# A change to a kernel

A Trainium2 kernel in raw Bass. Each change is traced through the code before it is run; then its result is given, and at the end why.

## The inputs

The reference program's inputs, by name, type and shape:

~~~text
x: float32 [64, 128, 256]
adj: float32 [64, 128, 128]
L0_gnn_W_q: float32 [256, 256]
L0_gnn_b_q: float32 [256]
L0_gnn_W_k: float32 [256, 256]
L0_gnn_b_k: float32 [256]
L0_gnn_W_v: float32 [256, 256]
L0_gnn_b_v: float32 [256]
L0_gnn_w_g: float32 [512]
L0_gnn_b_g: float32 []
L1_gnn_Wq: float32 [256, 256]
L1_gnn_bq: float32 [256]
L1_gnn_Wk: float32 [256, 256]
L1_gnn_bk: float32 [256]
L1_gnn_Wc: float32 [256, 256]
L1_gnn_gamma: float32 [256]
L1_gnn_beta: float32 [256]
L2_gnn_fc_w: float32 [256, 256]
L2_gnn_fc_b: float32 [256]
L2_gnn_q_w: float32 [1, 256]
L2_gnn_q_b: float32 [1]
L2_gnn_k_w: float32 [1, 256]
L2_gnn_k_b: float32 [1]
L3_gnn_Wq: float32 [256, 256]
L3_gnn_bq: float32 [256]
L3_gnn_Wk: float32 [256, 256]
L3_gnn_bk: float32 [256]
L3_gnn_Wv: float32 [256, 256]
L3_gnn_bv: float32 [256]
L3_gnn_Wo: float32 [256, 256]
L3_gnn_bo: float32 [256]
L3_gnn_gamma: float32 [256]
L3_gnn_beta: float32 [256]
~~~

## The kernel

This version passes the check below. Parts that the changes do not touch are left out, as marked.

~~~python
# ... lines 1 to 3 stand in the diff
P = 128
D = 256
C = D // P
H = 8
R = 4
HD = D // H
G = 4
U = 2
BANK = 512
LN_EPS = 1e-5
LOG_EPS = 1e-9
ADJ_MIN = 1e-8
# ... lines 16 to 60 stand in the diff
               L3_Wq, L3_bq, L3_Wk, L3_bk, L3_Wv, L3_bv, L3_Wo, L3_bo, L3_gamma, L3_beta, out):
    fp32, fp32r = mybir.dt.float32, mybir.dt.float32r
    ALU, ACT, AX = mybir.AluOpType, mybir.ActivationFunctionType, mybir.AxisListType
    QUADS = x.shape[0] // G
# ... lines 65 to 67 left out
    with ctx:
        def sb(name, shape, dt=fp32):
            return ctx.enter_context(nc.sbuf_tensor(name, shape, dt))
        def sem(name):
# ... lines 72 to 103 stand in the diff
        b3o = sb("b3o", [P, D])
        g3, be3 = sb("g3", [P, D]), sb("be3", [P, D])
# ... lines 106 to 122 left out
        x_in = sb("x_in", [P, G, D])
# ... lines 124 to 136 stand in the diff
        far1, far2 = sb("far1", [P, G, P]), sb("far2", [P, G, P])
        x1r = sb("x1r", [P, G, D])
        tT = sb("tT", [P, C, G, P])
        y1 = sb("y1", [P, G, D + 1])
# ... lines 141 to 147 stand in the diff
        m2, s2, e2, p2, p2T = (sb(n, [P, G, P]) for n in ("m2", "s2", "e2", "p2", "p2T"))
        nm2, sum2, rs2 = sb("nm2", [P, G]), sb("sum2", [P, G]), sb("rs2", [P, G])
# ... lines 150 to 165 stand in the diff
                                            for k in ("lnv", "rsta", "rstb", "rstc", "rstd", "nmr"))
        eps_col = sb("eps_col", [P, 1])
        weights_in = sem("weights_in")
        ident_done = sem("ident_done")
        const_done = sem("const_done")
        setup_full = sem("setup_full")
# ... lines 172 to 188 stand in the diff
        rst_done = {n: sem(f"rst_done{n}") for n in "13"}
        norm_done = {n: sem(f"norm_done{n}") for n in "13"}
        zn_done = {n: sem(f"zn_done{n}") for n in "13"}
        chain = {n: sem(f"dve_chain{n}") for n in "ABC"}
        act_chain = {n: sem(f"act_chain{n}") for n in "13"}
        pool_chain = sem("pool_chain")
        passed = sem("passed")
        out_ready = sem("out_ready")
# ... lines 197 to 203 stand in the diff
            emit(first)
            emit(second)
# ... lines 206 to 220 stand in the diff
        @block.sync
# ... lines 222 to 235 stand in the diff
                    need(eng, cols_done, q)
                    eng.dma_start(x_in[:, :, :], quad(graphs, q)).then_inc(x_loaded, 16)
                    eng.dma_start(adjA[:, :, :], quad(edges, q)).then_inc(adjA_loaded, 16)
                if "B" in step.stations:
# ... lines 240 to 252 stand in the diff
            eng.wait_ge(pool_chain, 1)
            eng.affine_select(out=ident[:, :], in_=ident[:, :], compare_op=ALU.not_equal, fill=1.0,
                              base=0, pattern=[[-1, P]], channel_multiplier=1).then_inc(ident_done, 1)
            def work(step):
                if "B" in step.stations:
                    q = step.quad["B"]
                    eng.wait_ge(edge_done, q + 1)
                    eng.sem_inc(passed, 1)
                    eng.tensor_scalar(far1[:, :, :], edge[:, :, :], -1.0, MASKED1, ALU.add, ALU.mult)\
                       .then_inc(far_done, 1)
                    eng.wait_ge(adjB_loaded, 16 * (q + 1))
                    eng.sem_inc(passed, 1)
                    eng.tensor_scalar(far2[:, :, :], adjB[:, :, :], -1.0, MASKED2, ALU.add, ALU.mult)\
                       .then_inc(far_done, 1)
                if "C" in step.stations:
                    q = step.quad["C"]
                    eng.wait_ge(zn_done["3"], q + 1)
                    need(eng, stored, 16 * q)
                    eng.tensor_tensor(o3[:, :, :], zn3[:, :, :], g3[:, :].unsqueeze(1).broadcast_to([P, G, D]),
                                      ALU.mult).then_inc(pool_chain, 1)
# ... lines 273 to 294 stand in the diff
                for g in range(G):
                    act(e[:, g, :], s[:, g, :], ACT.Exp, bias=nm[:, g:g + 1],
                        accum_out=sums[:, g:g + 1]).then_inc(exp_, 1)
            def norm(step, st, k, z, zn):
# ... lines 299 to 306 left out
                for g in range(G):
                    last = act(zn[:, g, :], z[:, g, :], ACT.Identity, bias=nmr[k][:, g:g + 1],
                               scale=rstd[k][:, g:g + 1])
                last.then_inc(zn_done[k], 1)
            flat = lambda t, c: t[:, c].rearrange("p g i -> p (g i)")
            def work(step):
# ... lines 313 to 319 stand in the diff
                                                     bias=eps_col[:, 0:1]))
                    elif s in ("a_Q0", "a_Q1"):
# ... lines 322 to 328 stand in the diff
                        take(step, s, lambda ps: act(x1r[:, U * c:U * c + U, :].rearrange("p g d -> p (g d)"), ps,
                                                     ACT.Copy))
                    elif s in ("b_t0", "b_t1"):
# ... lines 332 to 339 stand in the diff
                        take(step, s, lambda ps: act(p1T[:, :, :].rearrange("p g i -> p (g i)"), ps, ACT.Copy))
                    elif s == "b_ln1":
                        norm(step, "B", "1", z1, zn1)
# ... lines 343 to 349 left out
                    elif s == "b_P2T":
                        take(step, s, lambda ps: act(p2T[:, :, :].rearrange("p g i -> p (g i)"), ps, ACT.Copy))
                    elif s in ("c_Q0", "c_Q1"):
# ... lines 353 to 362 stand in the diff
        @block.vector
# ... lines 364 to 374 stand in the diff
            eng.tensor_scalar_mul(b0q_scaled[:, :], b0q[:, :], SCALE)
            eng.tensor_scalar_mul(b3q_scaled[:, :], b3q[:, :], SCALE)
            for n, name in enumerate(SETUP):
# ... lines 378 to 391 left out
                elif name == "cqk2":
                    ins = eng.tensor_tensor(cqk2[:, :], ps[:, 0:2], qkb2[:, :], ALU.add)
                elif name == "b3o":
                    ins = eng.tensor_tensor(b3o[:, :], ps[:, 0:D], b3o[:, :], ALU.add)
                ins.then_inc(setup_out, 1)
            def work(step):
                links = {st: 0 for st in step.stations}
                def link(st, ins):
                    links[st] += 1
                    ins.then_inc(chain[st], 1)
                    eng.wait_ge(chain[st], LINKS[st] * step.quad[st] + links[st])
                def begin(job):
# ... lines 404 to 441 stand in the diff
                    for g in range(G):
                        ins = eng.bn_stats(stats[k][:, g, :], z[:, g, :])
                    link(st, ins)
                    eng.sem_inc(passed, 1)
# ... lines 446 to 459 left out
                for s in step.order:
# ... lines 461 to 466 left out
                    elif s == "a_cols":
                        b, n = step.turn("a_V3")
                        eng.wait_ge(taken[b], n)
                        eng.tensor_scalar(ac[:, :, 0], v0[:, :, D], b0g[:, 0:1], None, ALU.add)
# ... lines 471 to 491 stand in the diff
                        link("B", eng.tensor_scalar(rr1[:, :], y1[:, :, D], r1[:, 0:1], None, ALU.add))
                        eng.wait_ge(far_done, 2 * step.quad["B"] + 2)
                        b, n, ps = begin(s)
                        for g in range(G):
                            ins = eng.scalar_tensor_tensor(out=s1[:, g, :], in0=ps[:, g * P:(g + 1) * P],
# ... lines 497 to 501 left out
                    elif s == "b_soft1":
                        eng.wait_ge(exp1, G * (step.quad["B"] + 1))
                        link("B", eng.reciprocal(rs1[:, :], sum1[:, :]))
                        for g in range(G):
                            ins = eng.scalar_tensor_tensor(out=p1[:, g, :], in0=e1[:, g, :], scalar=rs1[:, g:g + 1],
                                                           in1=edge[:, g, :], op0=ALU.mult, op1=ALU.mult)
                        ins.then_inc(p1_done, 1)
                    elif s in ("b_ctx0", "b_ctx1"):
# ... lines 510 to 517 stand in the diff
                    elif s == "b_ln1":
                        for b, n in step.turns(("b_ctx0", "b_ctx1")):
                            eng.wait_ge(taken[b], n)
# ... lines 521 to 527 left out
                    elif s == "b_kb":
                        b, n, ps = begin(s)
                        eng.wait_ge(qk_done, step.quad["B"] + 1)
                        for g in range(G):
                            ins = eng.scalar_tensor_tensor(out=m2[:, g, :], in0=ps[:, g * P:(g + 1) * P],
# ... lines 533 to 536 left out
                        link("B", eng.scalar_tensor_tensor(out=s2[:, :, :], in0=m2[:, :, :], scalar=LEAK,
                                                           in1=m2[:, :, :], op0=ALU.mult, op1=ALU.max))
# ... lines 539 to 544 left out
                    elif s in ("b_o0", "b_o1"):
                        b, n, ps = begin(s)
                        eng.scalar_tensor_tensor(out=x3T[:, c].rearrange("p g i -> p (g i)"), in0=ps,
                                                 scalar=b2[:, c:c + 1],
                                                 in1=x2T[:, c].rearrange("p g i -> p (g i)"),
                                                 op0=ALU.add, op1=ALU.add).then_inc(taken[b], 1)
                    elif s == "c_AT":
# ... lines 552 to 568 stand in the diff
                    elif s == "c_ln3":
                        for b, n in step.turns(("c_O0", "c_O1")):
                            eng.wait_ge(taken[b], n)
# ... lines 572 to 575 left out
        def _(eng):
            mm = eng.matmul
# ... lines 578 to 580 left out
            for n, name in enumerate(SETUP):
# ... lines 582 to 585 left out
                for k in range(C):
                    part = slice(k * P, (k + 1) * P)
                    two = dict(start=k == 0, stop=k == C - 1)
                    if name[:-1] in transposed:
                        last = eng.transpose(ps[:, part], transposed[name[:-1]][0][:, k, c * P:(c + 1) * P], ident[:, :])
# ... lines 591 to 596 left out
                    elif name == "b3o":
                        last = mm(ps[:, 0:D], b3v[:, k:k + 1].broadcast_to([P, P]), W3oT[:, k, :], **two)
                if name in ("u1", "v1", "qk2"):
                    w, b, width = {"u1": (W1kT, b1q, 1), "v1": (W1qT, b1k, 1), "qk2": (W2, qk2, 2)}[name]
                    for c in range(C):
                        for k in range(C):
                            rhs = b[:, k, :] if width == 2 else b[:, k:k + 1]
                            last = mm(ps[:, c * width:(c + 1) * width], w[:, k, c * P:(c + 1) * P], rhs,
# ... lines 605 to 607 left out
            def work(step):
                def begin(job, *inputs):
                    b, n = step.turn(job)
                    need(eng, taken[b], n - 1)
                    for other, m in step.turns(inputs):
                        if other != b:
                            eng.wait_ge(taken[other], m)
                    return b, general[b]
                def ready(*jobs):
                    for b, n in step.turns(jobs):
                        eng.wait_ge(taken[b], n)
# ... lines 619 to 625 stand in the diff
                    for k in range(C):
                        last = mm(ps, w[:, k, c * P:(c + 1) * P], src[:, k].rearrange("p g i -> p (g i)"),
                                  start=k == 0, stop=k == C - 1)
                    last.then_inc(full[b], 1)
                def project(job, src, graphs, w, width, *inputs):
                    b, ps = begin(job, *inputs)
                    for n, g in enumerate(graphs):
                        for k in range(C):
# ... lines 634 to 694 stand in the diff
                    chunk = slice(c * P, (c + 1) * P)
# ... lines 696 to 702 left out
                    elif s in ("a_Q0", "a_Q1", "a_K0", "a_K1"):
                        project_T(s, W0q if s[2] == "Q" else W0k, c, xT, "a_xT0", "a_xT1")
                    elif s[:3] == "a_V":
                        project(s, xT, [c], W0v, D + 2)
# ... lines 707 to 728 stand in the diff
                    elif s[:3] == "b_y":
                        project(s, x1T, [c], W1c, D + 1)
                    elif s == "b_S":
                        b, ps = begin(s, "b_t0", "b_t1")
                        for g in range(G):
                            for k in range(C):
                                last = mm(ps[:, g * P:(g + 1) * P], tT[:, k, g, :], x1T[:, k, g, :],
# ... lines 736 to 740 left out
                    elif s in ("b_ctx0", "b_ctx1"):
                        b, ps = begin(s, "b_PT", f"b_y{U * c + 1}")
                        for g in range(U):
                            last = mm(ps[:, g * D:(g + 1) * D], p1T[:, U * c + g, :], y1[:, U * c + g, 0:D],
# ... lines 745 to 754 left out
                    elif s == "b_P2T":
                        eng.wait_ge(p2_done, qB + 1)
                        turn_in(s, [p2[:, g, :] for g in range(G)])
                    elif s in ("b_o0", "b_o1"):
                        b, ps = begin(s, "b_P2T")
                        for g in range(G):
# ... lines 761 to 776 stand in the diff
        'L1_gnn_gamma', 'L1_gnn_beta', 'L2_gnn_fc_w', 'L2_gnn_fc_b', 'L2_gnn_q_w', 'L2_gnn_q_b',
        'L2_gnn_k_w', 'L2_gnn_k_b', 'L3_gnn_Wq', 'L3_gnn_bq', 'L3_gnn_Wk', 'L3_gnn_bk', 'L3_gnn_Wv',
        'L3_gnn_bv', 'L3_gnn_Wo', 'L3_gnn_bo', 'L3_gnn_gamma', 'L3_gnn_beta']
def kernel(**inputs):
# ... lines 781 to 791 left out
    shape = _np.asarray(inputs["x"]).shape
# ... lines 793 to 796 left out
~~~

## The check

Each version is built for the chip and then run in the instruction-level simulator with its race detector on. The run must end, and the outputs must be finite and agree with the reference within bounds. A version can fail by a data race, a semaphore race, a deadlock, NaN or inf, wrong values, a read of memory that it has not written, or a refusal by the build. The simulator fills memory that was never written with NaN and refuses most reads of bytes that still belong to an earlier tile.

## Change 1, to the kernel above

~~~diff
--- before.py
+++ after.py
@@ -1,3 +1,4 @@
+import re
 from contextlib import ExitStack
 import concourse.bass as bass
 from concourse import mybir
@@ -16,45 +17,68 @@
 MASKED1 = 1e18
 MASKED2 = 1e9
 LEAK = 0.01
-ORDER = [
-    "a_xT0", "a_xT1", "a_AT", "b_mask", "a_Q0", "a_K0", "a_Q1", "a_K1", "b_xr0", "b_xr1",
-    "a_V0", "a_V1", "a_V2", "a_V3", "a_cols", "b_t0", "b_t1", "a_rows0", "a_rows1",
-    "A0_scores", "b_y0", "b_y1", "b_y2", "b_y3", "A0_shift", "b_S",
-    "c_AT", "c_Q0", "c_K0", "c_Q1", "c_K1", "C0_scores", "b_soft1",
-    "c_V0", "c_V1", "C0_shift", "A0_out", "b_PT", "A1_scores", "b_ctx0", "b_ctx1", "b_ln1",
-    "c_xr0", "c_xr1", "A1_shift", "C0_out", "b_xT0", "b_xT1", "C1_scores",
-    "b_f0", "b_f1", "b_f2", "b_f3", "b_qk", "C1_shift", "A1_out", "b_kb", "b_soft2", "c_O0",
-    "C1_out", "b_P2T", "c_O1", "c_ln3", "b_o0", "b_o1",
-]
-NO_BANK = ("scores", "shift", "mask", "cols", "soft1", "soft2", "ln1", "ln3", "qk")
-def jobs_of(step):
-    if step.endswith("_out"):
-        return [step[:2] + "_av", step[:2] + "_sum"]
-    return [] if step.endswith(NO_BANK) else [step]
+TILES = G * C
+def tile_slots(station, work):
+    order = []
+    for n in range(TILES):
+        before, after = work.get(n, ((), ()))
+        order += [f"{station}_score{n}"]
+        if n % C == 0 and n:
+            order += [f"{station}_out{n // C - 1}"]
+        order += [*before, f"{station}_shift{n}", *after, f"{station}_turn{n}"]
+    return order
+ORDER = (
+    ["a_xT0", "a_xT1"]
+    + tile_slots("C", {
+        0: (["b_mask", "a_Q0"], ["b_xr0", "b_xr1"]),
+        1: (["b_t0"], ["b_t1"]),
+        2: (["b_y0"], ["b_y1", "b_y2"]),
+        3: (["b_y3"], ["b_S"]),
+        4: (["b_soft1", "b_PT"], ["a_K0"]),
+        5: (["b_ctx0"], ["b_ctx1", "b_ln1"]),
+        6: (["a_V0"], ["a_V1", "a_AT"]),
+        7: (["a_V2", "a_V3"], ["a_cols", "a_Q1"]),
+    })
+    + ["a_rows0", "a_rows1", "C_out3", "b_xT0", "b_xT1"]
+    + tile_slots("A", {
+        0: (["a_K1"], ["b_f0"]),
+        1: (["b_f1"], ["b_f2", "b_f3"]),
+        2: (["b_qk", "b_kb"], ["c_O0"]),
+        3: (["b_soft2", "b_P2T"], ["b_o0", "b_o1"]),
+        4: (["c_O1", "c_ln3"], ["c_Q0"]),
+        5: (["c_K0"], ["c_V0"]),
+        6: (["c_Q1"], ["c_AT"]),
+        7: (["c_K1"], ["c_V1"]),
+    })
+    + ["c_xr0", "c_xr1", "A_out3"]
+)
+NO_BANK = re.compile(r"[AC]_(score|shift|turn)|b_mask|a_cols|b_soft|b_ln|c_ln|b_qk")
+BANKS = 4
+STATION = {"c_Q": "B", "c_K": "B", "c_V": "B", "c_A": "B", "c_x": "B"}
 class Step:
     def __init__(self, stations, t, before):
         self.stations = stations
-        self.order = [s for s in ORDER if s[0].upper() in stations]
+        self.order = [s for s in ORDER if STATION.get(s[:3], s[0].upper()) in stations]
         self.quad = {"A": t, "B": t - 1, "C": t - 2}
-        jobs = [j for s in self.order for j in jobs_of(s)]
-        self.units = [s[:2] for s in self.order if s.endswith("_scores")]
-        self.place = {j: (n % 2, n // 2 + 1) for n, j in enumerate(jobs)}
-        self.banks = ((len(jobs) + 1) // 2, len(jobs) // 2)
+        jobs = [s for s in self.order if not NO_BANK.match(s)]
+        self.tiled = [s[0] for s in self.order if s.endswith("_score0")]
+        self.place = {j: (n % BANKS, n // BANKS + 1) for n, j in enumerate(jobs)}
+        self.jobs = [len(range(b, len(jobs), BANKS)) for b in range(BANKS)]
         self.before = before
     def after(self, steps=1):
-        return (self.before[0] + steps * self.banks[0], self.before[1] + steps * self.banks[1],
-                self.before[2] + steps * len(self.units))
+        jobs, tiles = self.before
+        return ([n + steps * m for n, m in zip(jobs, self.jobs)], tiles + steps * TILES * len(self.tiled))
     def turn(self, job):
         bank, n = self.place[job]
-        return bank, self.before[bank] + n
+        return bank, self.before[0][bank] + n
     def turns(self, jobs):
         last = {}
         for job in jobs:
             bank, n = self.place[job]
             last[bank] = max(n, last.get(bank, 0))
-        return [(bank, self.before[bank] + n) for bank, n in last.items()]
-    def unit(self, u):
-        return self.before[2] + self.units.index(u)
+        return [(bank, self.before[0][bank] + n) for bank, n in last.items()]
+    def tile(self, station, n):
+        return self.before[1] + TILES * self.tiled.index(station) + n
 def gnn_kernel(nc, x, adj, L0_W_q, L0_b_q, L0_W_k, L0_b_k, L0_W_v, L0_b_v, L0_w_g, L0_b_g,
                L1_Wq, L1_bq, L1_Wk, L1_bk, L1_Wc, L1_gamma, L1_beta,
                L2_fc_w, L2_fc_b, L2_q_w, L2_q_b, L2_k_w, L2_k_b,
@@ -72,32 +96,33 @@
             return ctx.enter_context(nc.semaphore(name))
         psum = ctx.enter_context(nc.psum_tensor("psum", [P, 8 * BANK], fp32))
         bank = lambda n: psum[:, n * BANK:(n + 1) * BANK]
-        scores = [bank(r).rearrange("p (g c j) -> p g c j", g=U, c=C) for r in range(R)]
-        turned = [bank(4 + b).rearrange("p (r i) -> p r i", r=R) for b in range(2)]
-        general = [bank(6), bank(7)]
+        scores = [bank(n).rearrange("p (r j) -> p r j", r=R) for n in range(2)]
+        turned = [bank(2 + n).rearrange("p (r i) -> p r i", r=R) for n in range(2)]
+        general = [bank(4 + n) for n in range(BANKS)]
         ident = sb("ident", [P, P])
         ident_r = sb("ident_r", [P, P], fp32r)
         ones = sb("ones", [P, HD])
         as_rows = lambda w: w.rearrange("(c p) n -> p c n", p=P)
         as_cols = lambda b: b.rearrange("(c p) -> p c", p=P)
         spread = lambda b: b.rearrange("(a n) -> a n", a=1).broadcast_to([P, b.shape[0]])
+        z1, zn1, z3, zn3, o3 = (sb(n, [P, G, D]) for n in ("z1", "zn1", "z3", "zn3", "o3"))
+        raw = lambda t, n: t[:, C * n:C * (n + 1), :]
         W0q, W0k = sb("W0q", [P, C, D]), sb("W0k", [P, C, D])
         W0v = sb("W0v", [P, C, D + 2])
         b0q, b0k, b0v, b0g = sb("b0q", [P, C]), sb("b0k", [P, C]), sb("b0v", [P, C]), sb("b0g", [P, 1])
         b0q_scaled = sb("b0q_scaled", [P, C])
-        W1q, W1k = sb("W1q", [P, C, D]), sb("W1k", [P, C, D])
-        W1qT, W1kT = sb("W1qT", [P, C, D]), sb("W1kT", [P, C, D])
+        W1q, W1k, W1qT, W1kT = raw(z3, 0), raw(z3, 1), raw(zn1, 0), raw(zn1, 1)
         W1qk = sb("W1qk", [P, C, D])
         W1c = sb("W1c", [P, C, D + 1])
         b1q, b1k = sb("b1q", [P, C]), sb("b1k", [P, C])
         u1 = sb("u1", [P, C])
         r1 = sb("r1", [P, 1])
         g1, be1 = sb("g1", [P, C]), sb("be1", [P, C])
-        W2 = sb("W2", [P, C, D])
+        W2 = raw(zn3, 0)
         W2T = sb("W2T", [P, C, D + 2])
         b2, qk2 = sb("b2", [P, C]), sb("qk2", [P, C, 2])
         qkb2, cqk2 = sb("qkb2", [P, 2]), sb("cqk2", [P, 2])
-        W3q, W3k, W3v, W3o = (sb(f"W3{n}", [P, C, D]) for n in "qkvo")
+        W3q, W3k, W3v, W3o = raw(zn3, 1), raw(o3, 0), raw(o3, 1), raw(z1, 0)
         W3qT, W3kT, W3vT, W3oT = (sb(f"W3{n}T", [P, C, D]) for n in "qkvo")
         b3q, b3k, b3v = sb("b3q", [P, C]), sb("b3k", [P, C]), sb("b3v", [P, C])
         b3q_scaled = sb("b3q_scaled", [P, C])
@@ -124,13 +149,14 @@
         adjA = sb("adjA", [P, G, P])
         xT = sb("xT", [P, C, G, P])
         wT0 = sb("wT0", [P, G, P])
-        qT0, kT0 = sb("qT0", [P, C, G, P]), sb("kT0", [P, C, G, P])
+        qT0 = sb("qT0", [P, C, G, P])
+        kD0 = sb("kD0", [P, C, G, R, P])
         v0 = sb("v0", [P, G, D + 2])
         ac = sb("ac", [P, G, 2])
         ac_hi = sb("ac_hi", [P, G, 2], fp32r)
         ac_lo = sb("ac_lo", [P, G, 2])
-        cols = [sb("cols_i", [P, G, R, HD]), sb("cols_j", [P, G, R, HD])]
-        rows = [sb("rows_i", [P, G, P], fp32r), sb("rows_j", [P, G, P], fp32r)]
+        cols = [sb("cols_i", [P, G, 4]), sb("cols_j", [P, G, 4])]
+        rows = [sb("rows_i", [4, G, P], fp32r), sb("rows_j", [4, G, P], fp32r)]
         x1T = sb("x1T", [P, C, G, P])
         adjB = sb("adjB", [P, G, P])
         edge = sb("edge", [P, G, P])
@@ -141,7 +167,6 @@
         rr1 = sb("rr1", [P, G])
         s1, e1, p1, p1T = (sb(n, [P, G, P]) for n in ("s1", "e1", "p1", "p1T"))
         nm1, sum1, rs1 = sb("nm1", [P, G]), sb("sum1", [P, G]), sb("rs1", [P, G])
-        z1, zn1 = sb("z1", [P, G, D]), sb("zn1", [P, G, D])
         x2T = sb("x2T", [P, C, G, P])
         f2 = sb("f2", [P, G, D + 2])
         qk = sb("qk", [P, G, 2])
@@ -150,16 +175,15 @@
         x3T = sb("x3T", [P, C, G, P])
         adjC = sb("adjC", [P, G, P])
         wT3 = sb("wT3", [P, G, P])
-        qT3, kT3 = sb("qT3", [P, C, G, P]), sb("kT3", [P, C, G, P])
+        qT3, kD3 = sb("qT3", [P, C, G, P]), sb("kD3", [P, C, G, R, P])
         v3 = sb("v3", [P, G, D])
         x3r = sb("x3r", [P, G, D])
         oT = sb("oT", [P, C, G, P])
-        z3, zn3, o3 = sb("z3", [P, G, D]), sb("zn3", [P, G, D]), sb("o3", [P, G, D])
-        negmax = sb("negmax", [P, R, U * C], fp32r)
-        expS = [sb(f"expS{n}", [P, R, U, C, P]) for n in range(2)]
-        pT = sb("pT", [P, R, U * C, P])
-        rinv = sb("rinv", [P, BANK])
-        onorm = sb("onorm", [P, U, C, P])
+        negmax = sb("negmax", [P, 2, R], fp32r)
+        expS = sb("expS", [P, 2, R, P])
+        pT = sb("pT", [P, R, 2 * C, P])
+        rinv = sb("rinv", [P, C, P])
+        onorm = sb("onorm", [P, C, P])
         stats = {n: sb(f"stats{n}", [P, G, 6]) for n in "13"}
         mv = {n: sb(f"mv{n}", [P, G, 2]) for n in "13"}
         lnv, rst0, rst1, rst2, rstd, nmr = ({n: sb(f"{k}{n}", [P, G]) for n in "13"}
@@ -172,17 +196,20 @@
         setup_out = sem("setup_out")
         x_loaded, adjA_loaded, adjB_loaded, adjC_loaded = (sem(n) for n in ("x_in_s", "adjA_s", "adjB_s", "adjC_s"))
         stored = sem("stored")
-        full = [sem("full0"), sem("full1")]
-        taken = [sem("taken0"), sem("taken1")]
+        full = [sem(f"full{b}") for b in range(BANKS)]
+        taken = [sem(f"taken{b}") for b in range(BANKS)]
         scored = sem("scored")
         negmaxed = sem("negmaxed")
         shifted = sem("shifted")
         exped = sem("exped")
-        t_full = [sem("t_full0"), sem("t_full1")]
-        t_taken = [sem("t_taken0"), sem("t_taken1")]
+        t_full = sem("t_full")
+        t_taken = sem("t_taken")
         cols_done = sem("cols_done")
         x1_done = sem("x1_done")
         edge_done, far_done = sem("edge_done"), sem("far_done")
+        x3r_done = sem("x3r_done")
+        proj3_done = sem("proj3_done")
+        wT3_done = sem("wT3_done")
         negmax1, exp1, p1_done = sem("negmax1"), sem("exp1"), sem("p1_done")
         negmax2, exp2, p2_done, qk_done = sem("negmax2"), sem("exp2"), sem("p2_done"), sem("qk_done")
         var_done = {n: sem(f"var_done{n}") for n in "13"}
@@ -197,7 +224,7 @@
         def need(eng, s, v):
             if not (isinstance(v, int) and v <= 0):
                 eng.wait_ge(s, v)
-        first = Step("A", 0, (0, 0, 0))
+        first = Step("A", 0, ([0] * BANKS, 0))
         second = Step("AB", 1, first.after())
         STEADY = QUADS - 2
         def steps(eng, emit):
@@ -206,15 +233,15 @@
             base = second.after()
             probe = Step("ABC", 2, base)
             with eng.Fori(0, STEADY) as n:
-                before = tuple(b + n * (a - b) for b, a in zip(base, probe.after()))
-                emit(Step("ABC", n + 2, before))
+                jobs = [b + n * m for b, m in zip(base[0], probe.jobs)]
+                emit(Step("ABC", n + 2, (jobs, base[1] + n * TILES * len(probe.tiled))))
             late = Step("BC", QUADS, probe.after(STEADY))
             emit(late)
             emit(Step("C", QUADS + 1, late.after()))
         SETUP = ["W1qT0", "W1qT1", "W1kT0", "W1kT1", "W2T0", "W2T1", "W3qT0", "W3qT1", "W3kT0", "W3kT1",
                  "W3vT0", "W3vT1", "W3oT0", "W3oT1", "W1qk0", "W1qk1", "u1", "v1", "r1", "qk2", "cqk2", "b3o"]
         after_setup = len(SETUP)
-        LINKS = {"A": 2, "B": 9, "C": 5}
+        LINKS = {"A": 2 + G, "B": 9, "C": 5 + G}
         transposed = {"W1qT": (W1q, W1qT), "W1kT": (W1k, W1kT), "W2T": (W2, W2T), "W3qT": (W3q, W3qT),
                       "W3kT": (W3k, W3kT), "W3vT": (W3v, W3vT), "W3oT": (W3o, W3oT)}
         block = ctx.enter_context(nc.Block())
@@ -222,14 +249,10 @@
         def _(eng):
             graphs = x.rearrange("b p d -> p b d")
             edges = adj.rearrange("b i j -> i b j")
-            results = out.rearrange("b p d -> p b d")
             def quad(view, q):
                 return view[:, bass.ds(q * G, G), :]
             for dst, src in WEIGHTS:
                 eng.dma_start(dst, src, allow_slow_non_contiguous=True).then_inc(weights_in, 16)
-            def store(q):
-                eng.wait_ge(out_ready, q + 1)
-                eng.dma_start(quad(results, q), o3[:, :, :]).then_inc(stored, 16)
             def transfers(step):
                 if "A" in step.stations:
                     q = step.quad["A"]
@@ -240,13 +263,9 @@
                     q = step.quad["B"]
                     need(eng, far_done, 2 * q)
                     eng.dma_start(adjB[:, :, :], quad(edges, q)).then_inc(adjB_loaded, 16)
-                if "C" in step.stations:
-                    q = step.quad["C"]
-                    need(eng, var_done["3"], q)
+                    need(eng, wT3_done, q)
                     eng.dma_start(adjC[:, :, :], quad(edges, q)).then_inc(adjC_loaded, 16)
-                    store(q)
             steps(eng, transfers)
-            eng.wait_ge(stored, 16 * QUADS)
         @block.gpsimd
         def _(eng):
             eng.memset(ident[:, :], 0.0).then_inc(pool_chain, 1)
@@ -273,22 +292,28 @@
                     eng.wait_ge(pool_chain, q + 2)
                     eng.tensor_tensor(o3[:, :, :], o3[:, :, :], be3[:, :].unsqueeze(1).broadcast_to([P, G, D]),
                                       ALU.add).then_inc(out_ready, 1)
+                    eng.wait_ge(out_ready, q + 1)
+                    eng.sem_inc(passed, 1)
+                    eng.dma_start(results[:, bass.ds(q * G, G), :], o3[:, :, :]).then_inc(stored, 16)
+            results = out.rearrange("b p d -> p b d")
             eng.wait_ge(weights_in, 16 * len(WEIGHTS))
             steps(eng, work)
+            eng.wait_ge(stored, 16 * QUADS)
         @block.scalar
         def _(eng):
+            eng.preload_act_table_set("natural_log_exp_and_others")
             eng.wait_ge(setup_out, after_setup)
             act = eng.activation
             def take(step, job, ins_of):
                 b, n = step.turn(job)
                 eng.wait_ge(full[b], n)
                 ins_of(general[b]).then_inc(taken[b], 1)
-            def exps(step, u):
-                n = step.unit(u)
-                e = expS[step.units.index(u) % 2]
+            def blocks(k_blocks, c, ps, bias):
                 for r in range(R):
-                    eng.wait_ge(shifted, R * n + r + 1)
-                    act(e[:, r], scores[r], ACT.Exp).then_inc(exped, 1)
+                    lanes = slice(HD * r, HD * (r + 1))
+                    last = act(k_blocks[lanes, c, :, r, :], ps[lanes, :].rearrange("p (g j) -> p g j", g=G),
+                               ACT.Identity, bias=bias[lanes, c:c + 1])
+                return last
             def soft(step, e, s, nm, sums, negmaxed_, exp_):
                 q = step.quad["B"]
                 eng.wait_ge(negmaxed_, q + 1)
@@ -313,7 +338,7 @@
                 for s in step.order:
                     c = int(s[-1]) if s[-1].isdigit() else 0
                     if s in ("a_xT0", "a_xT1"):
-                        need(eng, x1_done, 4 * step.quad["A"])
+                        need(eng, x1_done, C * G * step.quad["A"])
                         take(step, s, lambda ps: act(flat(xT, c), ps, ACT.Copy))
                     elif s == "a_AT":
                         take(step, s, lambda ps: act(wT0[:, :, :].rearrange("p g i -> p (g i)"), ps, ACT.Identity,
@@ -322,7 +347,7 @@
                         take(step, s, lambda ps: act(flat(qT0, c), ps, ACT.Identity, bias=b0q_scaled[:, c:c + 1],
                                                      scale=SCALE))
                     elif s in ("a_K0", "a_K1"):
-                        take(step, s, lambda ps: act(flat(kT0, c), ps, ACT.Identity, bias=b0k[:, c:c + 1]))
+                        take(step, s, lambda ps: blocks(kD0, c, ps, b0k))
                     elif s[:3] == "a_V":
                         take(step, s, lambda ps: act(v0[:, c, :], ps[:, 0:D + 2], ACT.Copy))
                     elif s in ("b_xr0", "b_xr1"):
@@ -332,8 +357,10 @@
                         take(step, s, lambda ps: act(flat(tT, c), ps, ACT.Identity, bias=u1[:, c:c + 1]))
                     elif s[:3] == "b_y":
                         take(step, s, lambda ps: act(y1[:, c, :], ps[:, 0:D + 1], ACT.Copy))
-                    elif s in ("A0_shift", "A1_shift", "C0_shift", "C1_shift"):
-                        exps(step, s[:2])
+                    elif s[2:7] == "shift":
+                        n = step.tile(s[0], c)
+                        eng.wait_ge(shifted, n + 1)
+                        act(expS[:, c % 2], scores[c % 2], ACT.Exp).then_inc(exped, 1)
                     elif s == "b_soft1":
                         soft(step, e1, s1, nm1, sum1, negmax1, exp1)
                     elif s == "b_PT":
@@ -353,10 +380,14 @@
                         take(step, s, lambda ps: act(flat(qT3, c), ps, ACT.Identity, bias=b3q_scaled[:, c:c + 1],
                                                      scale=SCALE))
                     elif s in ("c_K0", "c_K1"):
-                        take(step, s, lambda ps: act(flat(kT3, c), ps, ACT.Identity, bias=b3k[:, c:c + 1]))
+                        take(step, s, lambda ps: blocks(kD3, c, ps, b3k))
                     elif s in ("c_V0", "c_V1"):
                         take(step, s, lambda ps: act(v3[:, U * c:U * c + U, :].rearrange("p g d -> p (g d)"), ps,
                                                      ACT.Copy))
+                        if c == 1:
+                            for b, n in step.turns(("c_Q0", "c_Q1", "c_K0", "c_K1", "c_V0", "c_V1")):
+                                eng.wait_ge(taken[b], n)
+                            eng.sem_inc(proj3_done, 1)
                     elif s == "c_ln3":
                         norm(step, "C", "3", z3, zn3)
             steps(eng, work)
@@ -364,11 +395,10 @@
         def _(eng):
             eng.memset(ones[:, :], 1.0)
             eng.memset(eps_col[:, :], LOG_EPS)
-            eng.memset(cols[0][:, :, :, :], 0.0)
-            eng.memset(cols[1][:, :, :, :], 0.0).then_inc(const_done, 1)
-            eng.wait_ge(const_done, 1)
-            eng.memset(cols[0][:, :, :, 0:2], 1.0)
-            eng.memset(cols[1][:, :, :, 2:4], 1.0)
+            eng.memset(cols[0][:, :, :], 1.0)
+            eng.memset(cols[1][:, :, :], 1.0)
+            eng.memset(kD0[:, :, :, :, :], 0.0)
+            eng.memset(kD3[:, :, :, :, :], 0.0).then_inc(const_done, 1)
             eng.wait_ge(ident_done, 1)
             eng.tensor_copy(ident_r[:, :], ident[:, :]).then_inc(const_done, 1)
             eng.wait_ge(weights_in, 16 * len(WEIGHTS))
@@ -404,38 +434,34 @@
                     b, n = step.turn(job)
                     eng.wait_ge(full[b], n)
                     return b, n, general[b]
-                def maxima(u):
-                    n = step.unit(u)
-                    eng.wait_ge(scored, n + 1)
-                    eng.reduce_max(negmax[:, :, :].rearrange("p r k -> p (r k)"),
-                                   psum[:, 0:R * BANK].rearrange("p (k j) -> p k j", j=P),
-                                   axis=AX.X, negate=True).then_inc(negmaxed, 1)
-                def weigh(u):
-                    n = step.unit(u)
-                    w = wT0 if u[0] == "A" else wT3
-                    for k in range(U * C):
-                        g = U * int(u[1]) + k // C
-                        eng.wait_ge(t_full[k % 2], 2 * n + k // 2 + 1)
-                        eng.tensor_tensor(pT[:, :, k, :], turned[k % 2],
-                                          w[:, g, :].unsqueeze(1).broadcast_to([P, R, P]),
-                                          ALU.mult).then_inc(t_taken[k % 2], 1)
-                def attended(u):
-                    h = int(u[1])
-                    bs, ns, sums = begin(u + "_sum")
-                    eng.reciprocal(rinv[:, :], sums).then_inc(taken[bs], 1)
-                    eng.wait_ge(taken[bs], ns)
-                    ba, na, values = begin(u + "_av")
-                    as_unit = lambda t: t.rearrange("p (g c i) -> p g c i", g=U, c=C)
-                    if u[0] == "C":
-                        eng.tensor_tensor(oT[:, :, U * h:U * h + U, :].rearrange("p c g i -> p g c i"),
-                                          as_unit(values), as_unit(rinv[:, :]), ALU.mult).then_inc(taken[ba], 1)
+                def ready(*jobs):
+                    for b, n in step.turns(jobs):
+                        eng.wait_ge(taken[b], n)
+                def maxima(st, n):
+                    eng.wait_ge(scored, step.tile(st, n) + 1)
+                    eng.reduce_max(negmax[:, n % 2, :], scores[n % 2], axis=AX.X, negate=True)\
+                       .then_inc(negmaxed, 1)
+                def weigh(st, n):
+                    w = wT0 if st == "A" else wT3
+                    if n == 0 and st == "A":
+                        ready("a_AT")
+                    eng.wait_ge(t_full, step.tile(st, n) + 1)
+                    eng.tensor_tensor(pT[:, :, n % (2 * C), :], turned[n % 2],
+                                      w[:, n // C, :].unsqueeze(1).broadcast_to([P, R, P]),
+                                      ALU.mult).then_inc(t_taken, 1)
+                def attended(s, st, g):
+                    b, n, ps = begin(s)
+                    both = ps.rearrange("p (t c i) -> p t c i", t=2, c=C)
+                    link(st, eng.reciprocal(rinv[:, :, :], both[:, 1]))
+                    if st == "C":
+                        eng.tensor_tensor(oT[:, :, g, :], both[:, 0], rinv[:, :, :], ALU.mult)\
+                           .then_inc(taken[b], 1)
                         return
-                    eng.tensor_tensor(onorm[:, :, :, :], as_unit(values), as_unit(rinv[:, :]),
-                                      ALU.mult).then_inc(taken[ba], 1)
-                    eng.wait_ge(taken[ba], na)
+                    eng.tensor_tensor(onorm[:, :, :], both[:, 0], rinv[:, :, :], ALU.mult).then_inc(taken[b], 1)
+                    eng.wait_ge(taken[b], n)
                     for c in range(C):
-                        eng.scalar_tensor_tensor(out=x1T[:, c, U * h:U * h + U, :], in0=onorm[:, :, c, :],
-                                                 scalar=b0v[:, c:c + 1], in1=xT[:, c, U * h:U * h + U, :],
+                        eng.scalar_tensor_tensor(out=x1T[:, c, g, :], in0=onorm[:, c, :],
+                                                 scalar=b0v[:, c:c + 1], in1=xT[:, c, g, :],
                                                  op0=ALU.add, op1=ALU.add).then_inc(x1_done, 1)
                 def statistics(st, k, z):
                     q = step.quad[st]
@@ -471,21 +497,21 @@
                         link("A", eng.tensor_copy(ac[:, :, 1], v0[:, :, D + 1]))
                         link("A", eng.tensor_copy(ac_hi[:, :, :], ac[:, :, :]))
                         hi = ac_hi[:, :, :].bitcast(fp32)
-                        tiles = lambda t, n: t[:, :, n:n + 1].broadcast_to([P, G, R])
-                        eng.tensor_copy(cols[0][:, :, :, 2], tiles(hi, 0))
-                        eng.tensor_tensor(cols[0][:, :, :, 3], tiles(ac, 0), tiles(hi, 0), ALU.subtract)
-                        eng.tensor_copy(cols[1][:, :, :, 0], tiles(hi, 1))
-                        eng.tensor_tensor(cols[1][:, :, :, 1], tiles(ac, 1), tiles(hi, 1), ALU.subtract)\
+                        eng.tensor_copy(cols[0][:, :, 2], hi[:, :, 0])
+                        eng.tensor_tensor(cols[0][:, :, 3], ac[:, :, 0], hi[:, :, 0], ALU.subtract)
+                        eng.tensor_copy(cols[1][:, :, 0], hi[:, :, 1])
+                        eng.tensor_tensor(cols[1][:, :, 1], ac[:, :, 1], hi[:, :, 1], ALU.subtract)\
                            .then_inc(cols_done, 1)
                     elif s in ("a_rows0", "a_rows1"):
                         b, n, ps = begin(s)
-                        eng.tensor_copy(rows[c][:, :, :].rearrange("p g i -> p (g i)"), ps)\
+                        eng.tensor_copy(rows[c][:, :, :].rearrange("p g i -> p (g i)"), ps[0:4, :])\
                            .then_inc(taken[b], 1)
-                    elif s in ("A0_scores", "A1_scores", "C0_scores", "C1_scores"):
-                        maxima(s[:2])
-                    elif s in ("A0_out", "A1_out", "C0_out", "C1_out"):
-                        weigh(s[:2])
-                        attended(s[:2])
+                    elif s[2:7] == "score":
+                        maxima(s[0], c)
+                    elif s[2:6] == "turn":
+                        weigh(s[0], c)
+                    elif s[1:5] == "_out":
+                        attended(s, s[0], c)
                     elif s == "b_S":
                         b, n = step.turn("b_y3")
                         eng.wait_ge(taken[b], n)
@@ -510,8 +536,7 @@
                         b, n, ps = begin(s)
                         if c == 0:
                             need(eng, zn_done["1"], step.quad["B"])
-                            bx, nx = step.turn("b_xr1")
-                            eng.wait_ge(taken[bx], nx)
+                            ready("b_xr0", "b_xr1")
                         eng.tensor_tensor(z1[:, U * c:U * c + U, :].rearrange("p g d -> p (g d)"), ps,
                                           x1r[:, U * c:U * c + U, :].rearrange("p g d -> p (g d)"), ALU.add)\
                            .then_inc(taken[b], 1)
@@ -552,17 +577,21 @@
                         b, n, ps = begin(s)
                         eng.tensor_scalar_max(wT3[:, :, :].rearrange("p g i -> p (g i)"), ps, ADJ_MIN)\
                            .then_inc(taken[b], 1)
+                        ready(s)
+                        eng.sem_inc(wT3_done, 1)
                     elif s in ("c_xr0", "c_xr1"):
                         b, n, ps = begin(s)
                         eng.tensor_tensor(x3r[:, U * c:U * c + U, :], ps.rearrange("p (g d) -> p g d", g=U),
                                           b3o[:, :].unsqueeze(1).broadcast_to([P, U, D]), ALU.add)\
                            .then_inc(taken[b], 1)
+                        if c == 1:
+                            ready("c_xr0", "c_xr1")
+                            eng.sem_inc(x3r_done, 1)
                     elif s in ("c_O0", "c_O1"):
                         b, n, ps = begin(s)
                         if c == 0:
                             need(eng, zn_done["3"], step.quad["C"])
-                            bx, nx = step.turn("c_xr1")
-                            eng.wait_ge(taken[bx], nx)
+                            eng.wait_ge(x3r_done, step.quad["C"] + 1)
                         eng.tensor_tensor(z3[:, U * c:U * c + U, :].rearrange("p g d -> p (g d)"), ps,
                                           x3r[:, U * c:U * c + U, :].rearrange("p g d -> p (g d)"), ALU.add)\
                            .then_inc(taken[b], 1)
@@ -619,7 +648,7 @@
                 def turn_in(job, parts):
                     b, ps = begin(job)
                     for n, part in enumerate(parts):
-                        last = eng.transpose(ps[:, n * P:(n + 1) * P], part, ident[:, :])
+                        last = eng.transpose(ps[0:part.shape[-1], n * P:(n + 1) * P], part, ident[:, :])
                     last.then_inc(full[b], 1)
                 def project_T(job, w, c, src, *inputs):
                     b, ps = begin(job, *inputs)
@@ -634,61 +663,40 @@
                             last = mm(ps[:, n * width:(n + 1) * width], src[:, k, g, :], w[:, k, 0:width],
                                       start=k == 0, stop=k == C - 1)
                     last.then_inc(full[b], 1)
-                def score(u):
-                    n, h = step.unit(u), int(u[1])
-                    qT, kT = (qT0, kT0) if u[0] == "A" else (qT3, kT3)
-                    need(eng, exped, R * n)
-                    if u[0] == "A":
-                        for g in range(U):
-                            for r in range(R):
-                                lanes = slice(HD * r, HD * r + 4)
-                                mm(scores[r][:, g], rows[0][lanes, U * h + g, :],
-                                   rows[1][lanes, U * h + g, :].unsqueeze(1).broadcast_to([4, C, P]),
-                                   start=g == 0, stop=False, skip_group_check=True)
-                    for g in range(U):
-                        for c in range(C):
-                            for r in range(R):
-                                lanes = slice(HD * r, HD * (r + 1))
-                                last = mm(scores[r][:, g, c, :], qT[lanes, c, U * h + g, :],
-                                          kT[lanes, c, U * h + g, :],
-                                          start=u[0] == "C" and g == 0 and c == 0, stop=False,
-                                          skip_group_check=True)
-                    last.then_inc(scored, 1)
-                def shift(u):
-                    eng.wait_ge(negmaxed, step.unit(u) + 1)
+                def score(st, n):
+                    g, c, out = n // C, n % C, bank(n % 2)
+                    qT, kD = (qT0, kD0) if st == "A" else (qT3, kD3)
+                    need(eng, exped, step.tile(st, n) - 1)
+                    if st == "A":
+                        mm(out, rows[0][:, g, :], rows[1][:, g, :].unsqueeze(1).broadcast_to([4, R, P]),
+                           start=True, stop=False, skip_group_check=True)
+                    mm(out, qT[:, c, g, :], kD[:, c, g].rearrange("p r j -> p (r j)"),
+                       start=st == "C", stop=False, skip_group_check=True).then_inc(scored, 1)
+                def shift(st, n):
+                    eng.wait_ge(negmaxed, step.tile(st, n) + 1)
+                    mm(bank(n % 2), ident_r[:, :], negmax[:, n % 2, :].unsqueeze(2).broadcast_to([P, R, P]),
+                       start=False, stop=True, skip_group_check=True).then_inc(shifted, 1)
+                def turn(st, n):
+                    eng.wait_ge(exped, step.tile(st, n) + 1)
+                    need(eng, t_taken, step.tile(st, n) - 1)
                     for r in range(R):
-                        mm(bank(r), ident_r[:, :], negmax[:, r, :].unsqueeze(2).broadcast_to([P, U * C, P]),
-                           start=False, stop=True, skip_group_check=True).then_inc(shifted, 1)
-                def attend(u):
-                    n, h = step.unit(u), int(u[1])
-                    e, v = expS[step.units.index(u) % 2], (v0 if u[0] == "A" else v3)
-                    eng.wait_ge(exped, R * (n + 1))
-                    def turn(k):
-                        need(eng, t_taken[k % 2], 2 * n + k // 2)
+                        last = eng.transpose(turned[n % 2][:, r, :], expS[:, n % 2, r, :], ident[:, :])
+                    last.then_inc(t_full, 1)
+                def attend(s, st, g):
+                    v = v0 if st == "A" else v3
+                    b, ps = begin(s)
+                    eng.wait_ge(t_taken, step.tile(st, C * g) + C)
+                    first = C * (g % 2)
+                    for c in range(C):
                         for r in range(R):
-                            last = eng.transpose(turned[k % 2][:, r, :], e[:, r, k // C, k % C, :], ident[:, :])
-                        last.then_inc(t_full[k % 2], 1)
-                    def values(k):
-                        eng.wait_ge(t_taken[k % 2], 2 * n + k // 2 + 1)
-                        for r in range(R):
-                            col = (k % C) * P + HD * r
-                            last = mm(av[HD * r:HD * (r + 1), k * P:(k + 1) * P],
-                                      v[:, U * h + k // C, col:col + HD], pT[:, r, k, :], start=True, stop=True)
-                        return last
-                    turn(0)
-                    turn(1)
-                    ba, av = begin(u + "_av")
-                    values(0)
-                    turn(2)
-                    values(1)
-                    turn(3)
-                    values(2)
-                    values(3).then_inc(full[ba], 1)
-                    bs, sums = begin(u + "_sum")
+                            col = c * P + HD * r
+                            mm(ps[HD * r:HD * (r + 1), c * P:(c + 1) * P], v[:, g, col:col + HD],
+                               pT[:, r, first + c, :], start=True, stop=True)
                     for r in range(R):
-                        last = mm(sums[HD * r:HD * (r + 1), :], ones[:, :],
-                                  pT[:, r, :, :].rearrange("p k i -> p (k i)"), start=True, stop=True)
-                    last.then_inc(full[bs], 1)
+                        last = mm(ps[HD * r:HD * (r + 1), C * P:2 * C * P], ones[:, :],
+                                  pT[:, r, first:first + C, :].rearrange("p c i -> p (c i)"),
+                                  start=True, stop=True)
+                    last.then_inc(full[b], 1)
                 qA, qB, qC = (step.quad[st] for st in "ABC")
                 for s in step.order:
                     c = int(s[-1]) if s[-1].isdigit() else 0
@@ -707,22 +715,26 @@
                     elif s in ("a_rows0", "a_rows1"):
                         if c == 0:
                             eng.wait_ge(cols_done, qA + 1)
-                        turn_in(s, [cols[c][:, g].rearrange("p r n -> p (r n)") for g in range(G)])
-                    elif s in ("A0_scores", "A1_scores"):
-                        if s[1] == "0":
-                            ready("a_Q0", "a_Q1", "a_K0", "a_K1", "a_rows0", "a_rows1")
-                        score(s[:2])
-                    elif s in ("C0_scores", "C1_scores"):
-                        if s[1] == "0":
-                            ready("c_Q0", "c_Q1", "c_K0", "c_K1")
-                        score(s[:2])
-                    elif s.endswith("_shift"):
-                        shift(s[:2])
-                    elif s in ("A0_out", "A1_out", "C0_out", "C1_out"):
-                        attend(s[:2])
+                        turn_in(s, [cols[c][:, g, :] for g in range(G)])
+                    elif s[2:7] == "score":
+                        if s == "A_score0":
+                            ready("a_Q0", "a_K0", "a_rows0", "a_rows1")
+                        elif s == "A_score1":
+                            ready("a_Q1", "a_K1")
+                        elif s == "C_score0":
+                            eng.wait_ge(proj3_done, qC + 1)
+                        score(s[0], c)
+                    elif s[2:7] == "shift":
+                        shift(s[0], c)
+                    elif s[2:6] == "turn":
+                        turn(s[0], c)
+                    elif s[1:5] == "_out":
+                        if s == "A_out0":
+                            ready("a_V0", "a_V1", "a_V2", "a_V3")
+                        attend(s, s[0], c)
                     elif s in ("b_xr0", "b_xr1"):
                         if c == 0:
-                            eng.wait_ge(x1_done, 2 * C * (qB + 1))
+                            eng.wait_ge(x1_done, C * G * (qB + 1))
                         turn_in(s, [x1T[:, k, U * c + g, :] for g in range(U) for k in range(C)])
                     elif s in ("b_t0", "b_t1"):
                         project_T(s, W1qk, c, x1T)
@@ -761,16 +773,16 @@
                             last = mm(ps[:, g * P:(g + 1) * P], f2[:, g, chunk], p2T[:, g, :], start=True, stop=True)
                         last.then_inc(full[b], 1)
                     elif s == "c_AT":
-                        eng.wait_ge(adjC_loaded, 16 * (qC + 1))
+                        eng.wait_ge(adjC_loaded, 16 * (qB + 1))
                         turn_in(s, [adjC[:, g, :] for g in range(G)])
                     elif s in ("c_Q0", "c_Q1", "c_K0", "c_K1"):
-                        project_T(s, W3qT if s[2] == "Q" else W3kT, c, x3T)
+                        project_T(s, W3qT if s[2] == "Q" else W3kT, c, x3T, "b_o0", "b_o1")
                     elif s in ("c_V0", "c_V1"):
                         project(s, x3T, [U * c, U * c + 1], W3vT, D)
                     elif s in ("c_xr0", "c_xr1"):
                         turn_in(s, [x3T[:, k, U * c + g, :] for g in range(U) for k in range(C)])
                     elif s in ("c_O0", "c_O1"):
-                        project(s, oT, [U * c, U * c + 1], W3oT, D, f"C{c}_av")
+                        project(s, oT, [U * c, U * c + 1], W3oT, D, f"C_out{U * c}", f"C_out{U * c + 1}")
             steps(eng, work)
 _INS = ['x', 'adj', 'L0_gnn_W_q', 'L0_gnn_b_q', 'L0_gnn_W_k', 'L0_gnn_b_k', 'L0_gnn_W_v', 'L0_gnn_b_v',
         'L0_gnn_w_g', 'L0_gnn_b_g', 'L1_gnn_Wq', 'L1_gnn_bq', 'L1_gnn_Wk', 'L1_gnn_bk', 'L1_gnn_Wc',
~~~

### Trace

1. The hunks in order.
- `import re`; new `ORDER`, `tile_slots`, `NO_BANK`, `BANKS = 4`, `STATION`, and `Step` with per-bank counts and tile numbers.
- PSUM: scores in banks 0-1, turned in 2-3, general in 4-7.
- SBUF: raw weights alias z1/zn1/z3/zn3/o3; kT0/kT3 become block-diagonal kD0/kD3; cols, rows, negmax, expS, rinv, onorm are reshaped.
- Semaphores: four `full`/`taken`, single `t_full`/`t_taken`, new `x3r_done`, `proj3_done`, `wT3_done`. `LINKS` A is 2+G, C is 5+G.
- Sync: the store goes; adjC loads on quad B. Pool: issues the store.
- Scalar: table preload, `blocks`, tile-wise exp, `proj3_done`.
- Vector: memsets, `maxima`, `weigh`, `attended`, new readiness signals.
- Tensor: `turn_in` partition count, `score`, `shift`, `turn`, `attend`, waits.

2. Space. kD0 and kD3 are 2*4*4*128*4 = 16 KiB each against 4 KiB, so +24. Nine aliased weights give back 18, expS 12, cols nearly 4, rinv and onorm 2. The total shrinks by about 12 KiB.

3. Do aliased weights die before their hosts are written? W3o lies in z1, which Vector writes at `b_ctx0`; W2 and W3q lie in zn3, which Scalar writes in `norm`; W3k and W3v lie in o3, which Pool writes after `zn_done["3"]`. After the table preload Scalar waits with `eng.wait_ge(setup_out, after_setup)`. Vector takes every setup result before it steps on, and its inputs come from Tensor after the setup matmuls, which complete in program order. The last uses of W1kT, W1qT and W2 are u1, v1 and qk2, inside setup. Each raw view has its own half of a host, so no two overlap.

4. Bank counters. For job index n the bank is n % 4 and the turn n // 4 + 1, and `self.jobs` is the count per bank. `after` adds steps times those counts, and the Fori body forms `b + n * m`. Each step restarts at bank 0, but its counts start from the totals of that bank, so uneven banks do no harm. `need(eng, taken[b], n - 1)` makes a bank's fills and takes alternate, whichever engine takes.

5. Tile numbers. Steps A and AB have 8 tiles, ABC has 16 with C first, BC and C have 8. Every base is a multiple of 8, so `n % 2` keeps its parity across stations. Trip T = 0: `exped` need is -1 and is skipped. T = 2: `exped >= 1`, tile 0 has left bank 0. T = 15: `exped >= 14`, tile 13 has left bank 1. Within a tile, `scored`, `negmaxed`, `shifted`, `exped` hand the bank from Tensor to Vector, back, then to Scalar. No two engines share it.

6. Turned banks: `need(eng, t_taken, step.tile(st, n) - 1)` at T = 2 asks for 1, the taking of tile 0. expS half n % 2 is rewritten by the exp of tile n, which waits for shift n; turn n-2 precedes that on Tensor, and matmuls complete in order. negmax[:, n % 2] is likewise rewritten after score n, itself behind shift n-2.

7. pT slots. `weigh` writes slot n % 4. Graph g uses 2*(g % 2) and the next. Slot 0 is written again by tile 4, after turn 4; the order puts out0 right after score 2, so its reads are over. C_out3 stands before A_score0, so slots 2 and 3 are free when A tiles 2 and 3 are weighed. `attend` waits for `tile(st, C * g) + C`: at g = 3, base + 8. The slots are safe.

8. Matmul shapes. Score: stationary qT[:, c, g, :] is 128x128, moving kD[:, c, g] is 128x512, one whole bank. `blocks` fills lanes 32r..32r+31 in slot r, and the memset zeros the rest, so column (r, j) is head r alone. For A, a K=4 matmul on rows goes first with `start=True`, then the scores accumulate. The row products are (1, 1, hi, lo) by (hi, lo, 1, 1), the wanted sum. The transpose output is `ps[0:4]`, copied to rows [4, G, P]; partitions 0-3 are exactly what is read.

9. Does `start=True` in `attend` destroy sums? Each matmul there is a complete group; a later start in the quadrant clears only bits, as the Trainium skill's PSUM page states, and no earlier column accumulates again. Values use columns 0-255 and sums 256-511, matching `both[:, 0]` and `both[:, 1]`.

10. Links. a_cols links twice and the four A outs once each, so 6 = 2+G. C's five plus four is 9. The reciprocal's link orders rinv before the multiply, and `eng.wait_ge(taken[b], n)` orders onorm before its reads. x1_done gets 2 per graph, 8 per quad, and both readers use `C * G`.

11. Moved c_ jobs. c_Q0 waits for b_o0 and b_o1, in slot 3 while c_Q0 is in slot 4. Step 1 handles quad B = 0: `proj3_done` becomes 1, and step 2's C_score0 waits for qC + 1 = 1. qT3, kD3 and v3 are rewritten only after C_out3 on Tensor. x3r is written at the end of a step and read by c_O0 of the next under `x3r_done >= qC + 1`. wT3 is rewritten at c_AT, after C's last weigh, which Tensor waits for through `t_taken` before C_out3 and Vector then learns of through C_out3's `full`, and `ready(s)` covers later reads. oT is read behind C_out0/1 and C_out2/3.

12. Sync. adjC of quad q waits `wT3_done >= q`, which follows the reading of quad q-1 by Tensor through `full`. x_in and adjA wait `cols_done`; a_AT (slot 6) precedes a_V3 and a_cols (slot 7), so adjA is read by then. The removed `var_done` wait guarded only the old adjC lifetime.

13. Deadlock? Tensor, Vector and Scalar walk one order; each wait should name a job at or before its place. A_score1 needs a_K1, slot 0, and a_Q1, C slot 7: earlier. b_soft1 needs b_S, slot 3; `far_done` needs only Pool's B part, whose preceding C part ends with the previous step. b_xT follows b_ln1; b_P2T follows b_soft2. In the first step the order leaves a_Q0 through a_K1 in the right places. No wait points forward.

14. Does waiting on one of several banks suffice? a_cols waits only for a_V3 and b_S only for b_y3, while siblings sit in other banks. All siblings are written by Scalar, whose queue the Trainium skill's PSUM page calls strict FIFO, so b_y3's completion comes last. For b_ctx0, b_y1 stands likewise behind b_y0.

15. Store. Pool waits `out_ready >= q + 1` before the DMA, and the next o3 write waits `stored >= 16 * q`, one transfer in flight; the final wait is 16*QUADS. The gpsimd queue may issue a plain DMA. cols are memset once to 1.0, and slots 2-3 or 0-1 overwritten after several links. const_done still reaches 2. The preload call's builder behaviour is not printed; Exp, Ln and the cheap fillers belong to that named set.

16. Weighing: no fault was found. The riskiest new access is the pT slot reuse by tile n+4, closed by out g standing ahead of turn 2(g+2) in `tile_slots` with `t_taken` waited in `attend`. What remains is unseen setup code and the preload call. The forecast is a pass.

Verdict before the run: it passes the check (chance of passing: 80 in 100).

### Result

The version passed the check.

## Why change 1 passed

A near version deadlocked:

~~~text
DeadlockException: Deadlock detected!
simulate(): machine quiescent with 9 timeline(s) still parked — deadlock:
  Core 0: PE waits for DVE, DVE waits for ACT, ACT waits for PE.
  The program has branches, so an instruction said to be still to come may never run.
  Core 0: PE is stuck at I-2443 (Matmult, kernel.py:677): negmaxed (Sem119) is 19 and must be >= 20. DVE I-1043 (TensorReduce, kernel.py:442) adds 1 on each pass of its loop, and DVE is stuck in that loop at I-1079; 31 more instructions would add to it.
[cut]
~~~

From that version to this one:

~~~diff
--- before.py
+++ after.py
@@ -33,6 +33,6 @@
         0: (["b_mask", "a_Q0"], ["b_xr0", "b_xr1"]),
         1: (["b_t0"], ["b_t1"]),
-        2: (["b_y0"], ["b_S", "b_y1"]),
-        3: (["b_y2"], ["b_y3"]),
+        2: (["b_y0"], ["b_y1", "b_y2"]),
+        3: (["b_y3"], ["b_S"]),
         4: (["b_soft1", "b_PT"], ["a_K0"]),
         5: (["b_ctx0"], ["b_ctx1", "b_ln1"]),
~~~

The easiest place to break is the position of `b_S`. On Vector, `b_S` opens with `step.turn("b_y3")` and `eng.wait_ge(taken[b], n)`. Scalar makes that increment, after Tensor has filled `b_y3`.

In this version tile 3 is `3: (["b_y3"], ["b_S"])`, so Tensor, Vector and Scalar meet `C_score3`, `b_y3`, `C_shift3`, `b_S`. Vector has issued the maximum of tile 3 before it waits for `b_y3`. Tensor fills `b_y3` before it waits in `shift`, and Scalar takes it before its own wait on `shifted`.

The near version put `b_S` after `C_shift2` and `b_y3` after `C_shift3`. Vector then waits in `b_S` before `C_score3`. Tensor waits at `C_shift3` for that maximum, and Scalar, likely in its `C_shift3` branch, waits for Tensor before it can take `b_y3`. This is the message's ring of PE, DVE and ACT.

The number agrees: steps A and AB use 16 tiles, so C tile 3 of the first ABC step is tile 19 and `shift` needs `negmaxed` 20. Step AB escapes because it has no C tiles between the `b_y` jobs.

The deciding rule comes from the code: Tensor, Vector and Scalar walk one order, and each stops at each wait.

The trace in hindsight. The forecast was right. Step 13 decided it by concluding that waits point backward, but it never set the `b_S` wait for `b_y3` against `C_shift3`, the place where the near version stopped. Step 14 quoted that wait only for its sibling writes.

The recounts agree: 12 KiB freed, `exped` at least 14 at tile 15, 6 and 9 links, 8 increments of `x1_done` per quad.

Step 3 rests partly on left-out setup lines. Step 14 takes completion order from a queue that the Trainium skill's PSUM page calls strict FIFO. The pass settles step 15's doubt about the preload call for the build and the simulator; a chip was not run.

To carry over. When jobs are woven between the score and shift slots of one shared order, check that a Vector wait for a Scalar-taken job does not stand ahead of a score whose shift Tensor must pass before filling that job.
